# A change to a kernel

A Trainium2 kernel in raw Bass. Each change is traced through the code before it is run; then its result is given, and at the end why.

## The inputs

From the reference program:

~~~python
kernel_name = 'mk_macaron_d1_jaxref_r4_f051a0'
_drawn_inputs = setup_inputs
def setup_inputs(seed: int=0):
    np.random.seed(seed)
    _w = jnp.asarray
    def _L0_attn_setup():
        import jax, jax.numpy as jnp
        import numpy as np
        B, T, D = (2, 512, 512)
        QH, KVH = (16, 4)
        HD = D // QH
        def rotate_half(x):
            d = x.shape[-1] // 2
            return jnp.concatenate([-x[..., d:], x[..., :d]], axis=-1)
        def rope_tables(head_dim, seq_len, theta=10000.0):
            freqs = 1.0 / theta ** (jnp.arange(0, head_dim, 2, dtype=jnp.float32) / head_dim)
            t = jnp.arange(seq_len, dtype=jnp.float32)
            ang = t[:, None] * freqs[None, :]
            cos = jnp.tile(jnp.cos(ang), (1, 2))
            sin = jnp.tile(jnp.sin(ang), (1, 2))
            return (cos, sin)
        def apply_rope(x, cos, sin):
            c = cos[None, None, :, :]
            s = sin[None, None, :, :]
            return x * c + rotate_half(x) * s
        key = jax.random.key(seed)
        kx, kq, kk, kv, ko = jax.random.split(key, 5)
        scale = D ** (-0.5)
        return {'x': jax.random.normal(kx, (B, T, D), dtype=jnp.float32), 'wq': jax.random.normal(kq, (D, D), dtype=jnp.float32) * scale, 'wk': jax.random.normal(kk, (D, KVH * HD), dtype=jnp.float32) * scale, 'wv': jax.random.normal(kv, (D, KVH * HD), dtype=jnp.float32) * scale, 'wo': jax.random.normal(ko, (D, D), dtype=jnp.float32) * scale}
    _L0_attn_in = _L0_attn_setup()
    def _L0_ffn_setup():
        import jax, jax.numpy as jnp
        import numpy as np
        N_EXPERTS = 8
        TOP_K = 2
        D_MODEL = 512
        D_FF = 256
        BATCH, SEQ = (2, 512)
        def _trunc_normal(key, shape, fan_in):
            std = jnp.sqrt(1.0 / 3.0) / jnp.sqrt(float(fan_in))
            return jax.random.truncated_normal(key, -2.0, 2.0, shape, dtype=jnp.float32) * std
        key = jax.random.key(seed)
        kx, kr, k1, k2, k3 = jax.random.split(key, 5)
        x = jax.random.normal(kx, (BATCH, SEQ, D_MODEL), dtype=jnp.float32)
        router_w = jax.random.uniform(kr, (N_EXPERTS, D_MODEL), dtype=jnp.float32, minval=-1.0, maxval=1.0) / jnp.sqrt(float(D_MODEL))
        w1 = _trunc_normal(k1, (N_EXPERTS, D_MODEL, D_FF), D_MODEL)
        w2 = _trunc_normal(k2, (N_EXPERTS, D_MODEL, D_FF), D_MODEL)
        w3 = _trunc_normal(k3, (N_EXPERTS, D_FF, D_MODEL), D_FF)
        return {'x': x, 'router_w': router_w, 'w1': w1, 'w2': w2, 'w3': w3}
    _L0_ffn_in = _L0_ffn_setup()
    _d = {'L0_attn_x': _L0_attn_in['x'], 'L0_attn_wq': _L0_attn_in['wq'], 'L0_attn_wk': _L0_attn_in['wk'], 'L0_attn_wv': _L0_attn_in['wv'], 'L0_attn_wo': _L0_attn_in['wo'], 'L0_ffn_router_w': _L0_ffn_in['router_w'], 'L0_ffn_w1': _L0_ffn_in['w1'], 'L0_ffn_w2': _L0_ffn_in['w2'], 'L0_ffn_w3': _L0_ffn_in['w3']}
    _x0 = _d['L0_attn_x']
    _d['L0_attn_x'] = jax.random.normal(jax.random.fold_in(jax.random.key(seed), 1), (1, 2048, 512), dtype=_x0.dtype)
    del _x0
    return _d
def setup_inputs(seed=0):
    import zlib
    import numpy as np
    out = dict(_drawn_inputs(seed))
    spreads = {}
    factors = {}
    for name, (base, spread) in spreads.items():
        noise = np.random.default_rng([zlib.crc32(name.encode()), seed]).standard_normal(out[name].shape)
        drawn = base * np.exp(spread * noise) if base else spread * noise
        out[name] = jnp.asarray(drawn.astype(out[name].dtype))
    for name, factor in factors.items():
        out[name] = (out[name] * factor).astype(out[name].dtype)
    return out
~~~

## The kernel

This version passes the check below. Parts that the changes do not touch are left out, as marked.

~~~python
from contextlib import ExitStack
import concourse.bass as bass
from concourse import mybir
P = 128
T = 2048
D = 512
NT = T // P
NE = 8
FF = 256
NJ = 39
QH = 16
HD = 32
KVH = 4
NB = 4
# ... lines 15 to 45 left out
A_K = Q0 + 128 * KB1
# ... lines 47 to 50 left out
KEEP = 222912
END = 229344
# ... lines 53 to 76 left out
class Ring:
    def __init__(self):
        self.where, self.uses = {}, {}
        self.set_banks(list(range(8)))
    def set_banks(self, ids, at=0):
        self.ids, self.n = ids, at
# ... lines 83 to 86 left out
        bank = self.ids[self.n]
# ... lines 88 to 169 left out
def memory(nc, ctx, g):
    ctx.enter_context(nc.sbuf_tensor("fence", [P, (END - BASE) // 4 - 8], F32))
    keep = Area(nc, KEEP, END)
    g.Kc = keep("K", [P, C_PAD + 2])
    g.KB = keep("KB", [P, CBW], BF16)
    g.RT = keep("RT", [P, 4 * HD])
    g.PM = keep("PM", [P, 2, 16, 4])
    g.NM = keep("NM", [P, 16])
    g.M2 = keep("M2", [P, 4, 2, 4], F32R)
    g.mT = nc.alloc_sbuf_tensor_at("mT", [8, BQ], F32R, offset=keep.at)
    g.SM = keep("SM", [P, BQ])
    g.ones = keep("ones", [P, HD])
    cs = keep("cs", [P, 3, 64])
# ... lines 183 to 205 left out
    late = Area(nc, Q2, Q3)
    p.ST = late("ST", [P, 8, D])
    p.WE = late("WE", [P, 4, 768])
    late = Area(nc, Q3, A_K)
    p.WH = late("WQH", [P, 4, 768], F32R)
    p.WL = late("WQL", [P, 4, 768], F32R)
    p.XH = late("XHA", [P, 2, D], F32R)
    p.XL = late("XLA", [P, 2, D], F32R)
# ... lines 214 to 274 left out
def wait_room(g, R, q, eng):
    s, old = g.s, q - R.nx
    if old >= 0:
        eng.wait_ge(s(f"xst{R.f}_{old % R.nx}"), 16 * (old // R.nx + 1))
        bank, use = g.ring.where[("turn", R.f, 4 * old + 3)]
# ... lines 280 to 291 left out
    bank, use = g.ring.where[key]
# ... lines 293 to 295 left out
def pe_busy(g, n):
    for _ in range(n):
        g.nc.tensor.matmul(bk(g, 3), g.KB[:, CB_ONE:CB_ONE + P], g.KB[:, 0:512], start=True, stop=True)
def pe_turn(g, R, i):
# ... lines 300 to 303 left out
    bank = pe_take(g, ("turn", R.f, i))
# ... lines 305 to 307 left out
def act_turn(g, R, i):
    s, act = g.s, g.nc.scalar
    bank, use = g.ring.where[("turn", R.f, i)]
# ... lines 311 to 315 left out
def pe_logits(g, R, q):
# ... lines 317 to 319 left out
    bank = pe_take(g, ("logits", R.f, q))
    for c0, c1, k in [(0, 3, k) for k in range(4)] + [(3, 4, k) for k in range(4)]:
        if k == 0:
            for c in range(c0, c1):
                b0, u0 = g.ring.where[("turn", R.f, 4 * q + c)]
# ... lines 325 to 331 left out
    bank, use = g.ring.where[("logits", R.f, q)]
# ... lines 333 to 338 left out
    bank = pe_take(g, ("best", R.f, q))
# ... lines 340 to 342 left out
    bank, use = g.ring.where[("best", R.f, q)]
# ... lines 344 to 351 left out
def first_order():
    def turns(q):
        return [("turn", 0, 4 * q + c) for c in range(4)]
# ... lines 355 to 399 left out
def pe_first(g):
    for kind, _, i in first_order():
        if kind == "turn":
# ... lines 403 to 463 left out
    bank, use = g.ring.where[("best", f, 3)]
# ... lines 465 to 575 left out
def pe_route(g, f):
# ... lines 577 to 587 left out
    pe_busy(g, (30, 20)[f])
# ... lines 589 to 594 left out
    pe_busy(g, (18, 16)[f])
# ... lines 596 to 645 left out
def pe_experts(g, f):
# ... lines 647 to 704 left out
    pe_busy(g, 3)
# ... lines 706 to 749 left out
def dve_experts(g, f):
# ... lines 751 to 773 left out
    def weigh(j):
# ... lines 775 to 782 left out
    for j in range(NJ + 1):
# ... lines 784 to 791 left out
        if j >= 1:
            weigh(j - 1)
# ... lines 794 to 803 left out
    bank = pe_take(g, key)
# ... lines 805 to 811 left out
    bank, use = g.ring.where[key]
# ... lines 813 to 839 left out
    bank, use = g.ring.where[("found", G)]
# ... lines 841 to 854 left out
    bank = pe_take(g, ("found", G))
# ... lines 856 to 860 left out
    bank, use = g.ring.where[("found", G)]
# ... lines 862 to 872 left out
        bank, use = g.ring.where[("tsum", G)]
# ... lines 874 to 876 left out
    bank, use = g.ring.where[("found", G)]
# ... lines 878 to 887 left out
def project_plan(g):
    ring = g.ring
    ring.set_banks([5, 6, 7])
# ... lines 891 to 916 left out
    bank, use = g.ring.where[("stack", i, 4)]
# ... lines 918 to 974 left out
def dve_project(g):
# ... lines 976 to 1004 left out
    def rope_split(i):
# ... lines 1006 to 1008 left out
        turn = lambda lo: p.cs[:, b, lo:lo + 16].unsqueeze(1).to_broadcast([P, 20, 16])
# ... lines 1010 to 1014 left out
        dve.tensor_tensor(hd(p.t2[:])[:, :, 0:16], qk[:, :, 16:32], turn(32), ALU.mult)
        dve.tensor_tensor(hd(p.t2[:])[:, :, 16:32], qk[:, :, 0:16], turn(48), ALU.mult).then_inc(s("rope"), 1)
# ... lines 1017 to 1107 left out
def pe_project(g):
# ... lines 1109 to 1160 left out
    pe_busy(g, 14)
    pe.wait_ge(s("st0"), 32)
    pe_busy(g, 19)
    transp(0)
    pe_busy(g, 3)
# ... lines 1166 to 1179 left out
TILES = [(G, k) for G in range(4 * NB) for k in range(4 * (G // 4) + 4)]
LAST = {G: n for n, (G, k) in enumerate(TILES)}
MASKED = {n: i for i, n in enumerate(n for n, (G, k) in enumerate(TILES) if k >= G // 4 * 4)}
# ... lines 1183 to 1194 left out
LINKS = numbered(n for n, (G, k) in enumerate(TILES) if k in added_by_pool(G)[1:])
COPIED = numbered(n for n, (G, k) in enumerate(TILES) if k in added_by_dma(G)[:1])
MERGED = {G: n for n, (G, k) in enumerate(TILES) if added_by_dma(G) and k == 4 * (G // 4)}
ONTO = numbered(n for n, (G, k) in enumerate(TILES) if k in added_by_dma(G)[1:] or MERGED.get(G) == n)
PAIRED = numbered(n for n, (G, k) in enumerate(TILES) if k in added_by_dve(G)[1:])
SUMMED = numbered(n for n, (G, k) in enumerate(TILES) if k in summed_by_pe(G))
def buffer_of(n):
    return n % 2 if TILES[n][0] < 8 else n % 4
def held_before(n):
    return max((m for m in range(n) if buffer_of(m) == buffer_of(n)), default=None)
def link_with(n):
    G, k = TILES[n]
    first_two = added_by_pool(G)[:2]
    return LINKS[n + first_two[1] - k] if k == first_two[0] else LINKS[n]
def finish_plan(b):
    if b:
        todo = [[("part", b, 0)], [("part", b, 1)], [("part", b, 2), ("proj", b, 0)], [("part", b, 3), ("proj", b, 1)],
                [("proj", b, 2)], [("proj", b, 3)]]
        todo += [[("stats", b, c)] for c in range(4)]
    else:
        todo = [[("proj", b, c)] for c in range(4)]
        todo += [[("stats", b, c), ("wo", c)] for c in range(4)]
    todo += [[("store", b), ("solve", b)]]
    todo += [[("scale", b, c)] for c in range(4)]
    todo += [[("turn", 4 * b + c)] for c in range(4)]
    return todo + [[("logits", b)], [("best", b)]]
def attend_plan(g):
    ring, plan = g.ring, []
    ahead = [key for G in range(4, 4 * NB) for key in tops_of(G)]
    later = {}
    told, weight, given, extra, known, copying, free = 4, 0.0, 0.0, [], [], [], True
    def put(at, step):
        later.setdefault(at, []).append(step)
    def residual(at, b):
        put(at, ("xo", b))
        put(at + 10, ("xoy", b, 0))
        put(at + 22, ("xoy", b, 1))
    for n, (G, k) in enumerate(TILES):
        b = G // 4
        for j in range(4):
            at = 4 * n + j
            plan.append(("score", n, j))
            weight += (BQ - first(b, k)) / BQ
            while ahead and given < 1.1 * weight:
                key = ahead.pop(0)
                given += 1 if key[4] < key[1] // 4 else (key[3] + 1) / 4
                plan.append(key)
                if not ahead or ahead[0][1] != key[1]:
                    known.append((at + 1, key[1]))
                    told += 1
            due = later.pop(at, [])
            plan += due
            free = free or any(step[0] == "tsum" for step in due)
            if copying:
                plan.append(("foundcopy", copying.pop()))
            if j == 1 and extra:
                plan += extra.pop(0)
            if j == 3 and n:
                if known and known[0][0] <= at and free and n - 1 not in LAST.values():
                    copying.append(known.pop(0)[1])
                    plan.append(("solvemax", copying[0]))
                plan.append(("weigh", n - 1))
                if copying:
                    plan.append(("found", copying[0]))
                if n - 1 in LAST.values():
                    G0 = TILES[n - 1][0]
                    plan.append(("out", G0))
                    free = False
                    put(at + 4, ("tsum", G0))
                    put(at + 8, ("even", G0))
                    if G0 % 4 == 3:
                        if b == 1:
                            residual(at + 2, 0)
                        until = at + (34 if b == 1 else 9)
                        put(until, ("finish", G0 // 4))
                        residual(until + 62, G0 // 4 + 1)
            for step in [p for p in plan[-8:] if p[0] == "finish"]:
                plan.remove(step)
                extra += finish_plan(step[1])
        if (G, k) == (12, 1):
            plan.append(("up1", 0))
        if (G, k) in ((14, 4), (14, 9), (15, 6)):
            plan.append(("part", 3, {4: 0, 9: 1, 6: 2}[k]))
        if len(TILES) - 4 <= n < len(TILES) - 1:
            put(4 * n + 7, ("lead", 0, n + 4 - len(TILES)))
# ... lines 1280 to 1291 stand in the diff
    g.lent, g.back = range(7, 13), {}
    first_sums = [SUMMED[n] for n, (G, k) in enumerate(TILES) if G - 1 in g.lent and k == summed_by_pe(G)[0]]
    last = max(at for at, step in enumerate(plan) if step[0] == "top")
# ... lines 1295 to 1301 stand in the diff
        elif step == ("out", 15):
            ring.set_banks([5, 6, 0, 1, 2], 4)
        elif step[0] == "even" and step[1] in g.lent:
            ring.set_banks([4] + ring.oldest_first(), -1)
        elif step[0] == "weigh" and SUMMED.get(step[1]) in first_sums:
            g.back[TILES[step[1]][0]] = ring.uses[4]
            ids = [bank for bank in ring.oldest_first() if bank != 4]
            ring.set_banks(ids, len(ids) - 1)
        if step[0] in ("top", "tsum", "even", "found") or step[0] == "proj" and step[1] < 3:
            ring.take(step)
        elif step[0] == "lead" and step[2] == 0:
            ring.take(("proj", 3, step[1]))
        elif step[0] in ("turn", "logits", "best"):
            ring.take((step[0], 1, step[1]))
        if step[0] == "out":
            g.shared.append(("tsum", step[1]))
        elif step[0] == "foundcopy":
            g.shared.append(("found", step[1]))
    g.plan = plan
def all_projected(g, wait):
    wait(g.s("kone"), KVH)
    wait(g.s("ones"), 1)
    wait(g.s("pv"), NT)
    for bank in (5, 6, 7):
        wait(g.s(f"free{bank}"), g.projected[bank])
def score_bank(g, i):
    return i % 3 if i < g.wide else (5, 6, g.wide % 3, (g.wide + 1) % 3, (g.wide + 2) % 3)[(i - g.wide) % 5]
def pe_attend(g):
    s, pe, a, ident = g.s, g.nc.tensor, g.a, g.ident
    all_projected(g, pe.wait_ge)
    def score(n, j):
        G, k = TILES[n]
        o, i = first(G // 4, k), 4 * n + j
        if k == 0 and j == 0:
            pe.wait_ge(s(f"top{G % 4}"), 16 * (G // 4 + 1))
        bank = score_bank(g, i)
        if g.wide <= i < g.wide + 2:
            pe.wait_ge(s(f"free{bank}"), g.wide_after[bank])
        elif i > g.wide:
            pe.wait_ge(s("exp"), i - 4)
        elif i >= 3:
            pe.wait_ge(s("exp"), i - 2)
        pe.matmul(bk(g, bank)[:, o:BQ], g.Ks[0:98, G % 4, k * P:k * P + P], g.Qs[G // 4][0:98, G % 4 * 4 + j, o:BQ],
                  start=True, stop=True).then_inc(s("score"), 1)
    def weigh(n):
        G, k = TILES[n]
        o, b, q, last = first(G // 4, k), G // 4, G % 4, n == LAST[G]
        pe.wait_ge(s("exp"), 4 * n + 4)
        if n in MASKED:
            pe.wait_ge(s("mask"), MASKED[n] + 1)
        if k == 0 and G:
            pe.wait_ge(s("oT"), G)
        for h in range(4):
            ins = pe.matmul(bk(g, 3)[32 * h:32 * h + 32, o:BQ], g.V[:, k, q * HD:q * HD + HD],
                            a.P4[buffer_of(n)][:, h, o:BQ], start=(k == 0), stop=last)
        ins.then_inc(s("weigh"), 1)
        if last and G >= FIRST_SUMS:
            if G in MERGED:
                pe.wait_ge(s("onto"), 16 * (ONTO[MERGED[G]] + 1))
            else:
                pe.wait_ge(s("paired"), len(PAIRED))
            for h in range(4):
                ins = pe.matmul(bk(g, 4)[32 * h:32 * h + 32, :], g.ones[:], a.CD[:, h, :], start=False, stop=False)
            ins.then_inc(s("chain"), 1)
        if n in SUMMED:
            fresh = k == summed_by_pe(G)[0]
            if fresh and G:
                pe.wait_ge(s("sm"), G)
            if fresh and G in g.back:
                pe.wait_ge(s("free4"), g.back[G])
            for h in range(4):
                ins = pe.matmul(bk(g, 4)[32 * h:32 * h + 32, o:BQ], g.ones[:], a.P4[buffer_of(n)][:, h, o:BQ],
                                start=fresh, stop=last)
            ins.then_inc(s("sum"), 1)
    def tsum(key):
        bank = pe_take(g, key)
        pe.wait_ge(s("sm"), key[1] + 1)
        for c in range(4):
            ins = pe.transpose(bk(g, bank)[:, c * P:c * P + P], g.SM[:, c * P:c * P + P], ident)
        ins.then_inc(s(f"full{bank}"), 1)
    def even(key):
        b0, u0 = g.ring.where[("tsum", key[1])]
        pe.wait_ge(s(f"free{b0}"), u0 + 1)
        bank = pe_take(g, key)
        for c in range(4):
            for h in range(4):
                ins = pe.matmul(bk(g, bank)[32 * h:32 * h + 32, c * P:c * P + P],
                                a.R[:, c, h:h + 1].to_broadcast([P, HD]), ident, start=True, stop=True)
        ins.then_inc(s(f"full{bank}"), 1)
    def times_wo(bank, c, k):
        pe.matmul(bk(g, bank), a.OH[:, c, k, :], a.WOH[:, k, :], start=(k == 0), stop=False)
        pe.matmul(bk(g, bank), a.OH[:, c, k, :], a.WOL[:, k, :], start=False, stop=False)
        return pe.matmul(bk(g, bank), a.OL[:, k, c * P:c * P + P], a.WOH[:, k, :], start=False, stop=(k == 3))
    def lead(c, k):
        bank, _ = g.ring.where[("proj", 3, c)]
        if k == 0:
            pe_take(g, ("proj", 3, c))
            if c == 0:
                b0, u0 = g.ring.where[("even", 14)]
                pe.wait_ge(s(f"free{b0}"), u0 + 1)
            else:
                pe.wait_ge(s("exp"), 4 * len(TILES))
            pe.wait_ge(s("ol"), 15)
        times_wo(bank, c, k)
    def last_proj(key):
        _, b, c = key
        bank, _ = g.ring.where[key]
        if c < 3:
            pe.wait_ge(s("ol"), c + 16)
        else:
            b0, u0 = g.ring.where[("even", 15)]
            pe.wait_ge(s(f"free{b0}"), u0 + 1)
        times_wo(bank, c, 3).then_inc(s(f"full{bank}"), 1)
    def proj(key):
        _, b, c = key
        bank = pe_take(g, key)
        if b == 0 and c == 0:
            pe.wait_ge(s("rows"), 32)
        b0, u0 = g.ring.where[("even", 4 * b + 3)]
        if c == 0:
            b1, u1 = g.ring.where[("even", 4 * b + 2)]
            pe.wait_ge(s(f"free{b1}"), u1 + 1)
        pe.wait_ge(s(f"free{b0}"), u0 + 1)
        if b:
            pe.wait_ge(s("ol"), 4 * b + c + 1)
            for k in range(4):
                ins = times_wo(bank, c, k)
            ins.then_inc(s(f"full{bank}"), 1)
            return
        for k in range(4):
            ins = pe.matmul(bk(g, bank), a.OTs[b][:, k, c * P:c * P + P], a.WO[:, k, :], start=(k == 0), stop=(k == 3))
        ins.then_inc(s(f"full{bank}"), 1)
    for step in g.plan:
        kind = step[0]
        if kind == "even" and step[1] in g.lent:
            pe.wait_ge(s("sm"), step[1] + 1)
        if kind == "score":
            score(step[1], step[2])
        elif kind == "weigh":
            weigh(step[1])
        elif kind == "top":
            pe_top(g, step)
        elif kind == "found":
            pe_found(g, step[1])
        elif kind == "tsum":
            tsum(step)
        elif kind == "even":
            even(step)
        elif kind == "proj" and step[1] == 3:
            last_proj(step)
        elif kind == "proj":
            proj(step)
        elif kind == "lead":
# ... lines 1455 to 1461 stand in the diff
        elif kind == "best":
            pe_best(g, g.R1, step[1])
def act_attend(g):
    s, act, a = g.s, g.nc.scalar, g.a
    scale = float(HD) ** -0.5
    all_projected(g, act.wait_ge)
    def exp(n, j):
        G, k = TILES[n]
        o, i, old = first(G // 4, k), 4 * n + j, held_before(n)
        act.wait_ge(s("score"), i + 1)
        if j == 0 and old is not None:
            act.wait_ge(s("weigh"), old + 1)
            if old in SUMMED:
                act.wait_ge(s("sum"), SUMMED[old] + 1)
            elif old in COPIED:
                act.wait_ge(s("copied"), 16 * (COPIED[old] + 1))
            elif old in ONTO:
                act.wait_ge(s("onto"), 16 * (ONTO[old] + 1))
            elif TILES[old][0] == 15:
                act.wait_ge(s("paired"), PAIRED[max(old, min(PAIRED))] + 1)
            else:
                act.wait_ge(s("link"), link_with(old) + 1)
        act.activation(a.P4[buffer_of(n)][:, j, o:BQ], bk(g, score_bank(g, i))[:, o:BQ], ACT.Exp, scale=scale).then_inc(s("exp"), 1)
    def out(G):
        b = G // 4
        act.wait_ge(s("weigh"), LAST[G] + 1)
        if b >= 2 and G % 4 == 0:
            bank, use = g.ring.where[("proj", b - 1, 3)]
            act.wait_ge(s(f"full{bank}"), use + 1)
        act.copy(a.OTs[b][:, G % 4, :], bk(g, 3)).then_inc(s("oT"), 1)
        act.wait_ge(s("sum"), SUMMED[LAST[G]] + 1)
        act_shared(g, ("tsum", G))
        act.copy(g.SM[:], bk(g, 4)).then_inc(s("sm"), 1)
    def part(b, i):
        b0, u0 = g.ring.where[("even", 4 * b + 3 if b < 3 else 12 + i)]
        act.wait_ge(s(f"free{b0}"), u0 + 1)
        if i == 0:
            b1, u1 = g.ring.where[("best", 1, b - 1)]
            act.wait_ge(s(f"full{b1}"), u1 + 1)
        if b < 3:
            act.copy(a.OH[:, i, :, :], a.OTs[b][:, :, i * P:i * P + P]).then_inc(s("oh"), 1)
        else:
            act.copy(a.OH[:, :, i, :], a.OTs[b][:, i, :].rearrange("p (c n) -> p c n", c=4)).then_inc(s("oh"), 1)
    def weights(k):
        if k == 0:
            bank, use = g.ring.where[("proj", 0, 3)]
            act.wait_ge(s(f"full{bank}"), use + 1)
        act.copy(a.WOH[:, k, :], a.WO[:, k, :]).then_inc(s("oh"), 1)
    def scale_last(c):
        R = g.R1
        bank, use = g.ring.where[("proj", 3, c)]
        act.wait_ge(s("shift"), c + 1)
        if c == 0:
            wait_room(g, R, 3, act)
        act.activation(R.XN[:, 12 % (4 * R.nx) + c, :], bk(g, bank), ACT.Identity, bias=R.sm[:, 3, c:c + 1],
                       scale=R.sm[:, 2, c:c + 1]).then_inc(s("xn1"), 1)
    def keep(c):
        bank, use = g.ring.where[("proj", 3, c)]
        act.wait_ge(s("last"), c + 1)
        act.copy(a.XO[:, c, :], bk(g, bank)).then_inc(s(f"free{bank}"), 1)
    for step in g.plan:
        kind = step[0]
        if kind == "score":
            exp(step[1], step[2])
        elif kind == "scale1":
            scale_last(step[1])
        elif kind == "keep":
            keep(step[1])
        elif kind == "out":
            out(step[1])
        elif kind == "part":
            part(step[1], step[2])
        elif kind == "wo":
            weights(step[1])
        elif kind == "foundcopy":
            act_found(g, step[1])
        elif kind == "solve":
            act_sqrt(g, g.R1, 0, 4, step[1])
        elif kind == "var1":
            act_sqrt(g, g.R1, step[1], step[1] + 1, 3 + step[1])
        elif kind == "turn":
            act_turn(g, g.R1, step[1])
        elif kind == "split1":
            act_high(g, 1, step[1])
def pool_attend(g):
    s, pool, a = g.s, g.nc.gpsimd, g.a
    all_projected(g, pool.wait_ge)
    def mask(n):
        G, k = TILES[n]
# ... lines 1551 to 1554 left out
    def link(n):
        G, k = TILES[n]
# ... lines 1557 to 1567 left out
    def onto(n):
        G, k = TILES[n]
# ... lines 1570 to 1592 left out
    for step in g.plan:
# ... lines 1594 to 1613 left out
        elif step[0] == "split1" and step[1] < NE - 1:
            pool_low(g, 1, step[1])
def dve_attend(g):
# ... lines 1617 to 1620 left out
        bank, use = g.ring.where[key]
# ... lines 1622 to 1627 left out
            dve.tensor_tensor(bk(g, bank), bk(g, bank), a.XO[:, c, :], ALU.add).then_inc(s("last"), 1)
# ... lines 1629 to 1639 left out
    def proj_added(b, c):
        bank, use = g.ring.where[("proj", b, c)]
        dve.wait_ge(s(f"free{bank}"), use + 1)
    def tsum(key):
        bank, use = g.ring.where[key]
# ... lines 1645 to 1652 left out
        bank, use = g.ring.where[key]
# ... lines 1654 to 1658 left out
    def late(c):
        bank, use = g.ring.where[("even", 15)]
# ... lines 1661 to 1667 left out
    for step in g.plan:
# ... lines 1669 to 1680 left out
        elif kind == "proj":
# ... lines 1682 to 1691 left out
        elif kind == "late":
            late(step[1])
        elif kind == "var1":
            c = step[1]
            dve.wait_ge(s("last"), c + 1)
            dve.bn_stats(g.R1.st[:, c, :], bk(g, g.ring.where[("proj", 3, c)][0])).then_inc(g.dv.sem, 1)
            g.dv.up()
            dve_variance(g, g.R1, c, c + 1, 3 + c)
        elif kind == "norm1":
# ... lines 1701 to 1708 left out
def sp_attend(g):
# ... lines 1710 to 1714 left out
    def copied(n):
        G = TILES[n][0]
# ... lines 1717 to 1720 left out
    for step in g.plan:
# ... lines 1722 to 1732 left out
        elif kind == "store":
            bank, use = g.ring.where[("proj", b, 3)]
# ... lines 1735 to 1738 left out
        elif kind == "norm1" and b == 3:
            sp_store_xn(g, g.R1, 3)
        elif kind == "up1":
            if b:
                sp.wait_ge(s("weigh"), len(TILES))
# ... lines 1744 to 1754 left out
def build(nc, d, out):
    ctx = ExitStack()
    with ctx:
# ... lines 1758 to 1761 left out
        g.bank = [ctx.enter_context(nc.psum_tensor(f"bank{i}", [P, 2, 512], F32)) for i in range(4)]
# ... lines 1763 to 1766 left out
        g.ring = Ring()
# ... lines 1768 to 1781 left out
        for bank in range(8):
# ... lines 1783 to 1797 left out
        pe_busy(g, 16)
# ... lines 1799 to 1869 left out
~~~

## The check

Each version is built for the chip and then run in the instruction-level simulator with its race detector on. The run must end, and the outputs must be finite and agree with the reference within bounds. A version can fail by a data race, a semaphore race, a deadlock, NaN or inf, wrong values, a read of memory that it has not written, or a refusal by the build. The simulator fills memory that was never written with NaN and refuses most reads of bytes that still belong to an earlier tile. The race detector takes semaphore waits and drains, with what follows from them, as order. Queue order serves between TensorE's matmuls and transposes, except in the row-tile case below; on another engine it does not order a compute instruction's write after an earlier compute instruction's read, whatever the distance. It also counts as data races, when nothing orders them, two engines on one PSUM bank and 32-partition quadrant, reads included; two matmuls from different row tiles of one tiling mode into one bank and quadrant; and two Pool instructions in which different Q7 cores both read or both write the same 16 partitions, the cores being counted from each operand's start partition. A wait on an engine's compute instruction covers its earlier compute instructions. Most reads of SBUF or PSUM bytes last written under another tensor's name are refused, padding included.

## Change 1, to the kernel above

~~~diff
--- before.py
+++ after.py
@@ -1280,12 +1280,12 @@
         if k == 0:
             assert told > G, (told, G)
     assert not later and not extra and not ahead, (later, extra, len(ahead))
-    plan += [("weigh", len(TILES) - 1), ("out", 15), ("up1", 4), ("split1", 0), ("split1", 1), ("split1", 2)]
+    plan += [("weigh", len(TILES) - 1), ("out", 15), ("up1", 4), ("split1", 0), ("split1", 1)]
     plan += [("lead", 1, 0), ("tsum", 15), ("lead", 1, 1), ("even", 15), ("late", 0), ("late", 1), ("lead", 1, 2)]
-    plan += [("proj", 3, 0), ("var1", 0), ("late", 2), ("proj", 3, 1), ("norm1", 0), ("scale1", 0), ("late", 3), ("var1", 1), ("split1", 3)]
+    plan += [("proj", 3, 0), ("var1", 0), ("split1", 2), ("late", 2), ("proj", 3, 1), ("norm1", 0), ("scale1", 0), ("late", 3), ("var1", 1), ("split1", 3)]
     plan += [("lead", 2, k) for k in range(3)] + [("proj", 3, 2), ("norm1", 1), ("scale1", 1), ("var1", 2), ("turn", 12), ("keep", 0)]
-    plan += [("lead", 3, k) for k in range(3)] + [("proj", 3, 3), ("norm1", 2), ("scale1", 2), ("var1", 3), ("turn", 13)]
-    plan += [("norm1", 3), ("scale1", 3), ("keep", 1), ("turn", 14), ("turn", 15), ("keep", 2), ("keep", 3)]
+    plan += [("lead", 3, k) for k in range(3)] + [("proj", 3, 3), ("norm1", 2), ("scale1", 2), ("var1", 3), ("turn", 13), ("turn", 14)]
+    plan += [("norm1", 3), ("scale1", 3), ("keep", 1), ("turn", 15), ("keep", 2), ("keep", 3)]
     plan += [("split1", 4), ("split1", 5), ("split1", 6), ("split1", 7)]
     plan += [("logits", 3), ("best", 3), ("store", 3)]
     ring.set_banks([5, 6, 7], ring.n)
@@ -1295,7 +1295,7 @@
     g.wide = min(4 * step[1] + step[2] for step in plan[last + 8:] if step[0] == "score")
     for step in plan:
         if step == ("turn", 12):
-            ring.set_banks([6, 0, 7, 5], 3)
+            ring.set_banks([6, 2, 0, 7, 6, 0, 2], 6)
         if step == ("score", g.wide // 4, g.wide % 4):
             g.wide_after = {bank: ring.uses[bank] for bank in (5, 6)}
             ring.set_banks([7])
@@ -1455,7 +1455,7 @@
             lead(step[1], step[2])
         elif kind == "turn":
             if step[1] == 15:
-                pe_busy(g, 11)
+                pe_busy(g, 5)
             pe_turn(g, g.R1, step[1])
         elif kind == "logits":
             pe_logits(g, g.R1, step[1])
~~~

### Trace

1. The diff, hunk by hunk.
 - Tail plan: `("split1", 2)` moves from after `("split1", 1)` to after `("var1", 0)`. `("turn", 14)` moves ahead of `("norm1", 3)`, `("scale1", 3)` and `("keep", 1)`.
 - Ring at `("turn", 12)`: `[6, 0, 7, 5], 3` becomes `[6, 2, 0, 7, 6, 0, 2], 6`. This changes PSUM banks and the `free{bank}` semaphores.
 - `pe_busy` before turn 15: 11 becomes 5 matmuls into bank 3.

2. Ring convention. The body of `take` is partly left out. `set_banks([4] + ..., -1)` and `set_banks(ids, len(ids) - 1)` fit an index that advances before `bank = self.ids[self.n]`. Start 6 of seven entries then gives `ids[0]` first. Duplicates are harmless to a lookup by position.

3. Banks in hand. After `("out", 15)` the ring is `[5, 6, 0, 1, 2], 4`: proj(3,1) takes 5, tsum 15 takes 6, even 15 takes 0, proj(3,2) takes 1. Bank 2 is left untaken. proj(3,0) was taken earlier, at `("lead", 0, 0)`. With `set_banks([7])` in force it is on 7, if no later `even` in `g.lent` reset the ring.
 The old takes were turn 12:6, proj(3,3):0, turn 13:7, turn 14:5, turn 15:6, logits:0, best:7. The new ones are turn 12:6, proj(3,3):2, turn 13:0, turn 14:7, turn 15:6, logits:0, best:2. Seven takes match seven entries, with no wrap.

4. Can proj(3,3) overwrite a score still being read in bank 2? `lead(3, 0)` runs `pe_wait` through `pe_take`, then `pe.wait_ge(s("exp"), 4 * len(TILES))`. Every exp has therefore read its score bank before the first matmul there. Closed by that line.

5. Bank 0 for turn 13: its former holder is even 15. `last_proj` for c = 3 waits `free{b0}` at `u0 + 1` for `("even", 15)`, and it stands before turn 13 on the PE queue. Closed.

6. Bank 7 for turn 14: would the take wait on a keep that comes later? The holder, proj(3,0), is freed by `keep(0)`, which follows turn 12 and precedes `("lead", 3, 0)`. ACT reaches it before `scale1` 2. The old bank 5 would have needed `keep(1)`, which now stands after turn 14; the new list avoids that cycle.

7. Turn 14's data: it needs chunk 14, written by `scale_last(2)`. `("scale1", 2)` precedes it on ACT and depends on proj(3,2), earlier on PE. ACT then runs var1 3, turn 13, turn 14, scale1 3, keep 1, turn 15. var1 3 needs proj(3,3), which PE issues before turn 13. No cycle appears. Turn 15 still follows scale1 3.

8. Bank 6 for turn 15: turn 12's ACT read precedes keep 0. Bank 0 for logits: turn 13's read is earlier on ACT. `pe_logits` also looks up each turn's bank in `ring.where`.

9. Bank 2 for best: proj(3,3) is updated by DVE `last`, read by `bn_stats`, by `scale_last(3)` and by `keep(3)`, which increments `free2`. Does `keep(3)` cover the `bn_stats` read? Its own wait is `s("last")` only. But `scale_last(3)`, earlier on ACT, waits `s("shift")` at 4, a DVE result derived from those statistics. The free therefore follows all four accesses. `keep(3)` is before logits in the plan and needs nothing from best, so best cannot stall for ever.

10. `split1` 2 on ACT now runs after the square root of var1 0. That root needs proj(3,0) and DVE, and no printed line in that chain waits for an expert split. The relative order of splits 0 to 7 is unchanged, so numbering by split index holds. Pool's split waits later but has the same order among splits. The bodies of `act_high` and `pool_low` are left out.

11. `pe_busy` at turn 15 writes bank 3, last read by `act.copy(a.OTs[b]...)` in `out(15)`. The same ACT routine then signals `sm`, and `tsum(15)` waits `sm` at 16 before any of this on PE. Fewer busy matmuls remove no semaphore wait, since `pe_busy` has none.

12. After the phase, best sits in bank 2 instead of 7 and logits remain in 0. The later reader at `g.ring.where[("best", f, 3)]` follows the lookup. The fixed banks of `pe_route` and `pe_experts` are left out, so a later reuse of bank 2 cannot be settled from the printed lines.

13. Weighing: no printed fault. The riskiest new access is proj(3,3) in bank 2, closed by the wait for all exps; next is best in bank 2, closed by `keep(3)` after `scale_last(3)`. The remaining exposure is the hidden code of the second routing phase, where a race on bank 2 would be the likeliest failure. The forecast is a pass.

Verdict before the run: it passes the check (chance of passing: 83 in 100).

### Result

The version passed the check.

## Why change 1 passed

A near version failed with a data race:

~~~text
PsumBankConflict: PSUM bank conflict (core 0): PE WRITE(bank0) and the earlier Activation READ(bank0) both use PSUM bank 1, partitions 0-31, and nothing orders them: the earlier instruction is Activation instruction #1123 and engine PE is only synchronized with Activation instructions through #1122.
Prior Instruction I-16177 : ACT TensorCopy wait:S[last]>=3 out=[dt.float32@XO_158_set+1024:[[2048, 128], [1, 512]]] in=[dt.float32@bank0_set+512:[[1024, 128], [1, 512]]]  update:S[free1]++1
[cut]
~~~

From that version to this one:

~~~diff
--- before.py
+++ after.py
@@ -1296,5 +1296,5 @@
     for step in plan:
         if step == ("turn", 12):
-            ring.set_banks([6, 2, 0, 7, 6, 0, 7], 6)
+            ring.set_banks([6, 2, 0, 7, 6, 0, 2], 6)
         if step == ("score", g.wide // 4, g.wide % 4):
             g.wide_after = {bank: ring.uses[bank] for bank in (5, 6)}
~~~

The weak place is PSUM bank 1 after the plan ends. proj(3,2) sits there, and `keep(2)` is its last printed ACT reader.

In the near version best, the last entry, takes bank 7, which turn 14 last held. The message names the read as the copy into `XO` that waits `S[last]>=3` and updates `free1`, so it is `keep(2)`, instruction #1123. PE is synchronized only through #1122, likely turn 15's ACT work, which stands just before `keep(2)` in the plan. A PE write then meets bank 1. The message does not name its step, and the likely lines, those of the next phase, are left out.

`ring.set_banks([6, 2, 0, 7, 6, 0, 2], 6)` puts best in bank 2, the bank of proj(3,3). `act.copy(a.XO[:, c, :], bk(g, bank)).then_inc(s(f"free{bank}"), 1)` frees it in `keep(3)`, after `keep(2)` on ACT. The take's wait therefore covers both.

The kernel before the change had the same cover one step earlier: proj(3,3) and logits shared bank 0. The deciding rule, from the stated check, is that a wait on an engine's compute instruction covers its earlier compute instructions. The body of `pe_take` is left out, but the two runs agree with such a wait.

On a chip. No chip run of this version is shown, and a pass in the simulator leaves that open.

The trace in hindsight. The forecast was right. Step 9 decided it, tying best in bank 2 to `keep(3)`, but it used this only for bank 2. It missed that the same wait orders `keep(2)`'s read of bank 1 before later PE writes, and that logits in bank 0 no longer waits for `keep(3)`.

Step 13's "a race on bank 2 would be the likeliest failure" named the wrong bank: the near run raced on bank 1. Step 4's "`pe_wait` through `pe_take`" names a function not printed; `lead` calls `pe_take` directly. The seven takes in step 3 recount correctly.

Steps 2, 10 and 12 rested on left-out bodies; step 3's bank 7 for proj(3,0) stayed conditional. The pass settles step 12's doubt in the simulator only.

To carry over. When a bank rotation is rewritten, list which release each later take waits on and which other banks' reads that wait also covers; a bank absent from the new list may have been protected only through it.
